# A change to a kernel

A Trainium2 kernel in raw Bass. Each change is traced through the code before it is run; then its result is given, and at the end why.

## The inputs

From the reference program:

~~~python
kernel_name = 'mk_early_fusion_d1_tok_img1024_r4_ef8edb'
~~~

The reference program's inputs, by name, type and shape:

~~~text
x: float32 [8, 3, 96, 96]
txt: float32 [8, 128, 256]
L0_tok_W: float32 [256, 768]
L0_tok_b: float32 [256]
L0_tok_pos_embd: float32 [1, 36, 256]
L0_attn_Wq: float32 [256, 256]
L0_attn_bq: float32 [256]
L0_attn_Wk: float32 [256, 256]
L0_attn_bk: float32 [256]
L0_attn_Wv: float32 [256, 256]
L0_attn_bv: float32 [256]
L0_attn_Wo: float32 [256, 256]
L0_attn_bo: float32 [256]
L0_attn_Wqs: float32 [3, 16]
L0_attn_bqs: float32 [3]
L0_attn_Wks: float32 [3, 16]
L0_attn_bks: float32 [3]
L0_attn_Wvs: float32 [3, 16]
L0_attn_bvs: float32 [3]
L0_attn_temp: float32 []
L0_ffn_Wg: float32 [256, 8]
L0_ffn_bg: float32 [8]
L0_ffn_W1: float32 [8, 256, 1024]
L0_ffn_b1: float32 [8, 1024]
L0_ffn_W2: float32 [8, 1024, 256]
L0_ffn_b2: float32 [8, 256]
~~~

## The kernel

This version passes the check below. Parts that the changes do not touch are left out, as marked.

~~~python
from contextlib import ExitStack
import numpy as np
import concourse.bass as bass
from concourse import mybir
F32 = mybir.dt.float32
F32R = mybir.dt.float32r
I32 = mybir.dt.int32
ACT = mybir.ActivationFunctionType
ALU = mybir.AluOpType
AX = mybir.AxisListType
B, NIMG, NTXT, D, H, HD = 8, 36, 128, 256, 16, 16
PATCH, CH, IMG = 16, 3, 96
PD = CH * PATCH * PATCH
T = NIMG + NTXT
C = T // 2
NBLK = 2 * B
NTOK = B * T
E, HID = 8, 1024
P = 128
SLOTS = 128
TILES = (NTOK - E) // SLOTS + E
G = 4
DC = D // P
KC = PD // P
HC = HID // P
EB = 3
EPS = 1e-5
CONST = {}
SMALL = {}
def _columns(table, *items):
    at = 0
    for name, width in items:
        table[name] = (at, at + width)
        at += width
    return at
CONST_W = _columns(CONST, ("ident", P), ("before", P), ("iota", P), ("sel", G * P), ("restart", P),
                   ("tile_start", 32), ("full", P), ("tokid", NBLK), ("backward", E))
SMALL_W = _columns(SMALL, ("bq", 2), ("bk", 2), ("bv", 2), ("bk_rows", G), ("bqs_rows", 1),
                   ("bks_rows", 1), ("bvs_rows", 1), ("temp", 1), ("b1", E * HC), ("wg", DC * E))
def host_constants():
    c = np.zeros((P, CONST_W), np.float32)
    def put(name, value):
        a, b = CONST[name]
        c[:value.shape[0], a:b] = value.reshape(value.shape[0], b - a)
    put("ident", np.eye(P, dtype=np.float32))
    put("before", np.triu(np.ones((P, P), np.float32), 1))
    put("iota", np.tile(np.arange(P, dtype=np.float32), (P, 1)))
    sel = np.zeros((P, G, P), np.float32)
    for h in range(H):
        for k in range(3):
            row = 32 * (h % 4) + HD + k
            sel[3 * h + k, h // 4, row] = 1.0
            sel[64 + 3 * h + k, h // 4, row] = -1.0
    put("sel", sel)
    restart = np.ones((P, E, NBLK), np.float32)
    restart[:, :, 0] = 0.0
    put("restart", restart)
    put("tile_start", np.tile(SLOTS * np.arange(32, dtype=np.float32), (P, 1)))
    put("full", np.ones((P, P), np.float32))
    tok = C * np.arange(NBLK, dtype=np.float32)[None, :] + np.arange(P, dtype=np.float32)[:, None] - NTOK
    put("tokid", tok)
    put("backward", np.tile(E - np.arange(E, dtype=np.float32), (P, 1)))
    return c
def program(nc, patches, tok_wt, tok_b, pos3, txt, const, small, wq, wk, wv, wk_pad, wv_t, wo_t, wo_pad, mq, ma, mb,
            bo, bg, w1, w2, b2, out):
    x2_dram = nc.dram_tensor("normed_rows", [NTOK + 1, D], F32).ap()
    h2_dram = nc.dram_tensor("residual_rows", [NTOK + 1, D], F32).ap()
    out_rows = out.rearrange("b t d -> (b t) d")
    with ExitStack() as ctx:
        def sb(name, shape, dt=F32, scope=ctx):
            return scope.enter_context(nc.sbuf_tensor(name, shape, dt))
        def sem(name):
            return ctx.enter_context(nc.semaphore(name))
        pair01 = ctx.enter_context(nc.psum_tensor("bank01", [P, 2, 512], F32))
        pair23 = ctx.enter_context(nc.psum_tensor("bank23", [P, 2, 512], F32))
        bank = [pair01[:, 0, :], pair01[:, 1, :], pair23[:, 0, :], pair23[:, 1, :]]
        bank += [ctx.enter_context(nc.psum_tensor(f"bank{i}", [P, 512], F32)) for i in range(4, 8)]
# ... lines 78 to 84 left out
        with ExitStack() as st:
# ... lines 86 to 88 left out
            tokb_s = sb("tokb_s", [EB * NIMG, D], F32, st)
            emb = sb("emb", [EB * NIMG, 3, D], F32, st)
            wq_s = sb("wq_s", [P, 2, D], F32, st)
            wk_s = sb("wk_s", [P, 2, D], F32, st)
            wv_s = sb("wv_s", [P, 2, D], F32, st)
            wkp_s = sb("wkp_s", [P, DC, 512], F32, st)
            wvt_s = sb("wvt_s", [P, DC, D], F32, st)
            wot_s = sb("wot_s", [P, 2, D], F32, st)
            bv_cols = sb("bv_cols", [P, 2, C], F32, st)
            mq_s = sb("mq_s", [P, D], F32, st)
            ma_s = sb("ma_s", [P, 2, P], F32, st)
            mb_s = sb("mb_s", [P, 2, P], F32, st)
            bo_s = sb("bo_s", [C, D], F32, st)
        W1s = sb("W1s", [P, E, DC, HID])
        with ExitStack() as at:
            wqh, wql = (sb(n, [P, DC, 512], F32R, at) for n in ("wqh", "wql"))
            wkh, wkl = (sb(n, [P, DC, 512], F32R, at) for n in ("wkh", "wkl"))
            wch, wcl = (sb(n, [P, DC, 2, P], F32R, at) for n in ("wch", "wcl"))
            wvh, wvl = (sb(n, [P, DC, D], F32R, at) for n in ("wvh", "wvl"))
            wo_s = sb("wo_s", [P, G, D], F32, at)
            sel_r = sb("sel_r", [P, G, P], F32R, at)
            qbias = sb("qbias", [P, G], F32, at)
            cbias = sb("cbias", [P, 2], F32, at)
            obias = sb("obias", [C, D], F32, at)
            xhat = sb("xhat", [P, 2, D], F32, at)
            xth, xtl = (sb(n, [P, DC, T], F32R, at) for n in ("xth", "xtl"))
            crossa = sb("crossa", [P, T], F32, at)
            prod = sb("prod", [P, T], F32, at)
            prodh, prodl = (sb(n, [P, T], F32R, at) for n in ("prodh", "prodl"))
            qh, ql = (sb(n, [P, 2, G, T], F32R, at) for n in ("qh", "ql"))
            kh, kl = (sb(n, [P, G, T], F32R, at) for n in ("kh", "kl"))
            kbh, kbl = (sb(n, [P, 2, G, 4, T], F32R, at) for n in ("kbh", "kbl"))
            V = sb("V", [P, 2, 2, H, 32], F32, at)
            mx = sb("mx", [C, 8, 2, 2], F32, at)
            pr = sb("pr", [P, 4, 2, 2, T], F32, at)
            prt = sb("prt", [P, 4, 2, T], F32, at)
            den = sb("den", [P, T], F32, at)
            rden = sb("rden", [P, T], F32, at)
            AO = sb("AO", [P, G, T], F32, at)
        W2s = sb("W2s", [P, E, HC, D])
        X2 = sb("X2", [C, NBLK, D])
        x2t = sb("x2t", [P, 2, 4, C])
        bg_s = sb("bg_s", [C, E])
        b2_s = sb("b2_s", [P, E, D])
        lg = sb("lg", [C, NBLK, E])
# ... lines 134 to 145 left out
        base = sb("base", [P, E])
# ... lines 147 to 165 left out
        Y = sb("Y", [P, D])
        def con(name, rows=P):
            a, b = CONST[name]
            return cst[0:rows, a:b]
        def smal(name):
            a, b = SMALL[name]
            return sml[:, a:b]
        ident = con("ident")
        ld_pat, ld_const, ld_txt, ld_small, ld_w, ld_img = (sem(n) for n in (
            "ld_pat", "ld_const", "ld_txt", "ld_small", "ld_w", "ld_img"))
# ... lines 176 to 180 left out
        parts_hi, parts_done = sem("parts_hi"), sem("parts_done")
# ... lines 182 to 189 left out
        t_ps, prt_ok, pv_ps = sem("t_ps"), sem("prt_ok"), sem("pv_ps")
        den_ok, rden_ok, ao_ok = sem("den_ok"), sem("rden_ok"), sem("ao_ok")
        o_ps, hb_ok, h_ok = sem("o_ps"), sem("hb_ok"), sem("h_ok")
        dve_step, aggr1, v_zero, bv_spread = sem("dve_step"), sem("aggr1"), sem("v_zero"), sem("bv_spread")
        hot_ok, rank_ps, slots_hot, slots_ps, lgsub_ok, ex_ok = (sem(n) for n in (
            "hot_ok", "rank_ps", "slots_hot", "slots_ps", "lgsub_ok", "ex_ok"))
        x2_ok, g_ps, g_ok, lg_ps = sem("x2_ok"), sem("g_ps"), sem("g_ok"), sem("lg_ps")
        ids_ok, et_ok = sem("ids_ok"), sem("et_ok")
        gx_in, gh_in, sc_out = sem("gx_in"), sem("gh_in"), sem("sc_out")
        tx_ps, tx_ok, l1_ps, z_ok, zt_ps, silu_ok, b1_ok, l2_ps, y1_ok, y_ok = (sem(n) for n in (
            "tx_ps", "tx_ok", "l1_ps", "z_ok", "zt_ps", "silu_ok", "b1_ok", "l2_ps", "y1_ok", "y_ok"))
        NW = 11
        PARTS = [(0, 80), (80, C)]
        def first(b):
            return isinstance(b, int) and b == 0
        def few(b):
            return isinstance(b, int) and b < 2
        def piece_bank(pb, piece_):
            alone = {"x": 0, "cross": 1, "q0": 2, "q1": 3, "k0": 4, "k1": 5, "v": 7}
            shared = {"x": 6, "cross": 7, "q0": 6, "k0": 7, "k1": 6, "q1": 6, "v": 7}
            return bank[(alone if first(pb) else shared)[piece_]]
        def kb_count(b, u):
            return 64 * (b - u) + 128
        block = ctx.enter_context(nc.Block())
        @block.sync
        def _(sp):
            sp.dma_start(pat_s[:, :, :], patches.rearrange("(k p) n -> p k n", p=P)).then_inc(ld_pat, 16)
            sp.dma_start(tokw_s[:, :, :], tok_wt.rearrange("(k p) e -> p k e", p=P)).then_inc(ld_pat, 16)
            sp.dma_start(pos_s[:, :], pos3).then_inc(ld_pat, 16)
            sp.dma_start(tokb_s[:, :], tok_b.partition_broadcast(EB * NIMG)).then_inc(ld_pat, 16)
            for a, b in ((NIMG, 68), (68, C)):
                sp.dma_start(Hs[a:b, 0:NBLK:2, :],
                             txt[:, a - NIMG:b - NIMG, :].rearrange("b p d -> p b d")).then_inc(ld_txt, 16)
            for a, b in PARTS:
                sp.dma_start(Hs[a:b, 1:NBLK:2, :],
                             txt[:, C - NIMG + a:C - NIMG + b, :].rearrange("b p d -> p b d")).then_inc(ld_txt, 16)
            sp.dma_start(cst[:, :], const).then_inc(ld_const, 16)
            sp.dma_start(sml[:, :], small).then_inc(ld_small, 16)
            for dst, src in ((wq_s, wq), (wk_s, wk), (wv_s, wv)):
                sp.dma_start(dst[:, :, :], src.rearrange("(k p) e -> p k e", p=P)).then_inc(ld_w, 16)
            for dst, src in ((wkp_s, wk_pad), (wvt_s, wv_t), (wot_s, wo_t)):
                sp.dma_start(dst[:, :, :], src.rearrange("(k p) e -> p k e", p=P)).then_inc(ld_w, 16)
            sp.dma_start(wo_s[:, :, :], wo_pad.rearrange("(k p) e -> p k e", p=P)).then_inc(ld_w, 16)
            sp.dma_start(mq_s[:, :], mq).then_inc(ld_w, 16)
            sp.dma_start(ma_s[:, :, :], ma).then_inc(ld_w, 16)
            sp.dma_start(mb_s[:, :, :], mb).then_inc(ld_w, 16)
            sp.dma_start(bo_s[:, :], bo.partition_broadcast(C)).then_inc(ld_w, 16)
            for b in range(B):
                m, k = b // EB, b % EB
                if k == 0:
                    sp.wait_ge(emb_done, m + 1)
                sp.dma_start(Hs[0:NIMG, 2 * b, :], emb[NIMG * k:NIMG * (k + 1), m, :]).then_inc(ld_img, 16)
            def k_blocks(pb, u):
                sp.wait_ge(kh_ok, 2 * pb + 2)
                for j in range(4):
                    sp.dma_start(kbh[32 * j:32 * j + 32, u, :, j, :].bitcast(F32),
                                 kh[32 * j:32 * j + 32, :, :].bitcast(F32)).then_inc(kb_ok[u], 16)
                sp.wait_ge(kl_ok, 2 * pb + 2)
                for j in range(4):
                    sp.dma_start(kbl[32 * j:32 * j + 32, u, :, j, :].bitcast(F32),
                                 kl[32 * j:32 * j + 32, :, :].bitcast(F32)).then_inc(kb_ok[u], 16)
# ... lines 251 to 275 left out
        def _(pe):
            mm = nc.tensor.matmul
            pe.wait_ge(ld_pat, 64)
            for m in range(3):
# ... lines 280 to 283 left out
                last.then_inc(emb_ps, 1)
            pe.wait_ge(ld_w, 16 * NW)
            pe.wait_ge(ld_small, 16)
            for d in range(DC):
# ... lines 288 to 304 left out
            def passes(out_ap, w_hi, w_lo, x_hi, x_lo, more=False):
                terms = [(w, x, d) for w, x in ((w_hi, x_hi), (w_lo, x_hi), (w_hi, x_lo)) for d in range(DC)]
                for n, (w, x, d) in enumerate(terms):
                    last = mm(out_ap, w(d), x(d), start=(n == 0), stop=(not more and n == len(terms) - 1))
                return last
            def turn_x(pb):
                pe.wait_ge(xhat_ok, pb + 1)
                if not few(pb):
                    pe.wait_ge(ql_ok, 2 * pb)
                for c in range(2):
                    for d in range(DC):
                        last = nc.tensor.transpose(piece_bank(pb, "x")[:, P * (2 * d + c):P * (2 * d + c) + P],
                                                   xhat[:, c, P * d:P * d + P], ident)
                last.then_inc(xt_ps, 1)
            def cross_operands(pb):
                pe.wait_ge(xtl_ok, pb + 1)
                if not first(pb):
                    pe.wait_ge(v_ok, pb)
                for x in range(2):
                    last = passes(piece_bank(pb, "cross")[:, T * x:T * x + T], lambda d: wch[:, d, x, :], lambda d: wcl[:, d, x, :],
                                  lambda d: xth[:, d, :], lambda d: xtl[:, d, :])
                last.then_inc(cr_ps, 1)
            def out_projection(ob):
                pe.wait_ge(ao_ok, G * ob + G)
                if isinstance(ob, int) and ob == B - 1:
                    pe.wait_ge(h_ok, B - 1)
                elif isinstance(ob, int) and ob == B - 2:
                    pe.wait_ge(v_ok, B)
                else:
                    pe.wait_ge(kl_ok, 2 * ob + 5)
                for c in range(2):
                    for g in range(G):
                        last = mm(bank[7][0:C, D * c:D * c + D], AO[:, g, C * c:C * c + C], wo_s[:, g, :],
                                  start=(g == 0), stop=(g == G - 1))
                last.then_inc(o_ps, 1)
            def q_groups(pb, half):
                if half == 1 and not first(pb):
                    pe.wait_ge(kl_ok, 2 * pb + 2)
                for x in range(2):
                    g = 2 * half + x
                    last = passes(piece_bank(pb, f"q{half}")[:, T * x:T * x + T], lambda d: wqh[:, d, P * g:P * g + P],
                                  lambda d: wql[:, d, P * g:P * g + P], lambda d: xth[:, d, :], lambda d: xtl[:, d, :])
                last.then_inc(q_ps, 1)
            def k_groups(pb, half):
                if half == 1 and not first(pb):
                    pe.wait_ge(ql_ok, 2 * pb + 1)
                if half == 0:
                    pe.wait_ge(prods_ok, pb + 1)
                for x in range(2):
                    g = 2 * half + x
                    o = piece_bank(pb, f"k{half}")[:, T * x:T * x + T]
                    passes(o, lambda d: wkh[:, d, P * g:P * g + P], lambda d: wkl[:, d, P * g:P * g + P],
                           lambda d: xth[:, d, :], lambda d: xtl[:, d, :], more=True)
                    mm(o, sel_r[:, g, :], prodh[:, :], start=False, stop=False)
                    last = mm(o, sel_r[:, g, :], prodl[:, :], start=False, stop=True)
                last.then_inc(k_ps, 1)
            def v_rows(pb):
                if not few(pb):
                    pe.wait_ge(h_ok, pb - 1)
                for c in range(2):
                    last = passes(piece_bank(pb, "v")[0:C, D * c:D * c + D], lambda d: xth[:, d, C * c:C * c + C],
                                  lambda d: xtl[:, d, C * c:C * c + C], lambda d: wvh[:, d, :], lambda d: wvl[:, d, :])
                last.then_inc(v_ps, 1)
            def piece(k, pb):
                if k == 0:
                    turn_x(pb)
                elif k == 1:
                    cross_operands(pb)
                elif k == 2:
                    q_groups(pb, 0)
                elif k in (3, 4):
                    k_groups(pb, k - 3)
                elif k == 5:
                    if not few(pb):
                        out_projection(pb - 2)
                elif k == 6:
                    q_groups(pb, 1)
                else:
                    v_rows(pb)
            def scores(b, u, p):
                if p == 0:
                    pe.wait_ge(kb_ok[u], kb_count(b, u))
                if not (isinstance(b, int) and b == 0 and p == 0):
                    pe.wait_ge(sub_ok, 8 * b + p)
                g, j = p // 2, 2 * (p % 2)
                for c in range(2):
                    for n, (q, kb) in enumerate(((qh, kbh), (ql, kbh), (qh, kbl))):
                        last = mm(bank[c][0:C, 0:2 * T], q[:, u, g, C * c:C * c + C], kb[:, u, g, j:j + 2, :],
                                  start=(n == 0), stop=(n == 2))
                last.then_inc(s_ps, 1)
            def turn_probs(b, p):
                pe.wait_ge(exp_ok, 8 * b + p + 1)
                if not (isinstance(b, int) and b == 0 and p == 0):
                    pe.wait_ge(prt_ok, 8 * b + p)
                for x in range(2):
                    for k in range(2):
                        for c in range(2):
                            at_ = P * (2 * k + c)
                            last = nc.tensor.transpose(bank[2 + x][0:C, at_:at_ + P],
                                                       pr[:, p % 4, c, x, C * k:C * k + C], ident)
                last.then_inc(t_ps, 1)
            def weigh_values(b, u, p):
                g = p // 2
                if p == 0:
                    pe.wait_ge(v_ok, b + 1)
                if p % 2 == 0 and not (isinstance(b, int) and b == 0 and g < 2):
                    pe.wait_ge(ao_ok, G * b + g - 1)
                pe.wait_ge(prt_ok, 8 * b + p + 1)
                for h in (2 * p, 2 * p + 1):
                    j = h % 4
                    for k in range(2):
                        last = mm(bank[4 + g % 2][32 * j:32 * j + 32, 0:T], V[:, u, k, h, :], prt[:, h % 4, k, :],
                                  start=(k == 0), stop=(k == 1))
                last.then_inc(pv_ps, 1)
            def batch(b, u, project=True):
                for s in range(8):
                    scores(b, u, s)
                    tb, tu, tp = (b, u, s - 2) if s >= 2 else (b - 1, 1 - u, s + 6)
                    if s >= 2 or not first(b):
                        turn_probs(tb, tp)
                    if project:
                        piece(s, b + 1)
                    elif s == 5:
                        out_projection(b - 1)
                    if s >= 2 or not first(b):
                        weigh_values(tb, tu, tp)
            pe.wait_ge(parts_done, 1)
            pe.wait_ge(pads_zero, 1)
            for k in range(8):
                piece(k, 0)
            batch(0, 0)
            with pe.Fori(0, (B - 2) // 2) as i:
                batch(2 * i + 1, 1)
                batch(2 * i + 2, 0)
            batch(B - 1, 1, project=False)
            for p in (6, 7):
                turn_probs(B - 1, p)
                weigh_values(B - 1, 1, p)
            out_projection(B - 1)
            def turn_rows(q):
                pe.wait_ge(x2_ok, 2 * q + 2)
                if q >= 2:
                    pe.wait_ge(g_ok, q - 1)
                for x in range(2):
                    for d in range(DC):
                        n = 2 * x + d
                        last = nc.tensor.transpose(bank[q % 2][:, C * n:C * n + C], X2[:, 2 * q + x, P * d:P * d + P],
                                                   ident[0:C, 0:C])
                last.then_inc(g_ps, 1)
            def gate(q):
                pe.wait_ge(g_ok, q + 1)
                for x in range(2):
                    blk = 2 * q + x
                    for d in range(DC):
                        last = mm(bank[2][0:C, E * blk:E * blk + E], x2t[:, q % 2, 2 * x + d, :],
                                  smal("wg")[:, E * d:E * d + E], start=(d == 0), stop=(d == DC - 1))
                last.then_inc(lg_ps, 1)
# ... lines 462 to 468 left out
            mm(bank[3][0:C, 0:E * NBLK], con("full", C)[:, 0:C], earlier[:, :, :], start=False, stop=True)
            mm(bank[4][:, 0:E], con("full", C), upto[:, :, NBLK - 1], start=True, stop=True).then_inc(rank_ps, 1)
            pe.wait_ge(slots_hot, 1)
            for blk in range(NBLK):
# ... lines 473 to 475 left out
            def turn_tile(t):
                pe.wait_ge(gx_in, 16 * t + 16)
                for d in range(DC):
                    last = nc.tensor.transpose(bank[6][:, P * d:P * d + P], gx[:, P * d:P * d + P], ident)
                last.then_inc(tx_ps, 1)
            def first_product(t, e):
                pe.wait_ge(tx_ok, t + 1)
                for n in range(2):
                    for d in range(DC):
                        last = mm(bank[n][:, :], xt[:, d, :], W1s[:, bass.ds(e, 1), d, 512 * n:512 * n + 512],
                                  start=(d == 0), stop=(d == DC - 1))
                    last.then_inc(l1_ps, 1)
            def turn_hidden(t):
                pe.wait_ge(z_ok, 2 * t + 2)
                for k in range(HC):
                    last = nc.tensor.transpose(bank[2 + k // 4][:, P * (k % 4):P * (k % 4) + P], z[:, P * k:P * k + P], ident)
                    if k % 4 == 3:
                        last.then_inc(zt_ps, 1)
            def second_product(t, e):
                pe.wait_ge(silu_ok, HC * t + HC)
                if not first(t):
                    pe.wait_ge(y1_ok, t)
                for k in range(HC):
                    last = mm(bank[4][:, 0:D], ht[:, k, :], W2s[:, bass.ds(e, 1), k, :], start=(k == 0), stop=(k == HC - 1))
                last.then_inc(l2_ps, 1)
            def expert(t):
                return pe.value_load(et[0:1, bass.ds(t, 1)], min_val=0, max_val=E - 1)
# ... lines 503 to 519 left out
        def _(act):
# ... lines 521 to 523 left out
            def high_x(pb):
                act.wait_ge(xt_ps, pb + 1)
                fn(xth[:, :, :].rearrange("p d (c t) -> p (d c) t", c=2),
                   piece_bank(pb, "x")[:, :].rearrange("p (n t) -> p n t", t=P)[:, :, 0:C], ACT.Copy).then_inc(xth_ok, 1)
            def cross_a(pb):
                act.wait_ge(cr_ps, pb + 1)
                fn(crossa[:, :], piece_bank(pb, "cross")[:, 0:T], ACT.Identity, bias=cbias[:, 0:1]).then_inc(cra_ok, 1)
            def high_q(pb, u, half):
                act.wait_ge(q_ps, 2 * pb + half + 1)
                for x in range(2):
                    g = 2 * half + x
                    last = fn(qh[:, u, g, :], piece_bank(pb, f"q{half}")[:, T * x:T * x + T], ACT.Identity, bias=qbias[:, g:g + 1])
                last.then_inc(qh_ok, 1)
            def high_k(pb, u, half):
                if half == 0 and not first(pb):
                    act.wait_ge(kb_ok[1 - u], kb_count(pb - 1, 1 - u))
                act.wait_ge(k_ps, 2 * pb + half + 1)
                for x in range(2):
                    g = 2 * half + x
                    last = fn(kh[:, g, :], piece_bank(pb, f"k{half}")[:, T * x:T * x + T], ACT.Identity,
                              bias=smal("bk_rows")[:, g:g + 1])
                last.then_inc(kh_ok, 1)
            def values(pb, u):
                act.wait_ge(v_ps, pb + 1)
                fn(V[0:C, u, :, :, 0:HD], piece_bank(pb, "v")[0:C, :].rearrange("p (k h f) -> p k h f", k=2, h=H),
                   ACT.Copy).then_inc(v_ok, 1)
            def piece(k, pb, u):
                if k == 0:
                    high_x(pb)
                elif k == 1:
                    cross_a(pb)
                elif k in (2, 6):
                    high_q(pb, u, k // 4)
                elif k in (3, 4):
                    high_k(pb, u, k - 3)
                elif k == 7:
                    values(pb, u)
            def copy_turned(b, p):
                act.wait_ge(t_ps, 8 * b + p + 1)
                if not (isinstance(b, int) and b == 0 and p < 2):
                    act.wait_ge(pv_ps, 8 * b + p - 1)
                r = 2 * (p % 2)
                fn(prt[0:C, r:r + 2, :, :].rearrange("p h k (c t) -> p h (k c) t", c=2),
                   pair23[0:C, :, :].rearrange("p h (n t) -> p h n t", t=P)[:, :, :, 0:C], ACT.Copy).then_inc(prt_ok, 1)
            def exps(b, p):
                act.wait_ge(sub_ok, 8 * b + p + 1)
                w = pr[0:C, p % 4, :, :, :]
                fn(w, w, ACT.Exp).then_inc(exp_ok, 1)
            def batch(b, u, project=True):
                for s in range(8):
                    if s >= 2:
                        copy_turned(b, s - 2)
                    elif not first(b):
                        copy_turned(b - 1, s + 6)
                    exps(b, s)
                    if project:
                        piece(s, b + 1, 1 - u)
# ... lines 581 to 601 left out
            def copy_tile(t):
                act.wait_ge(tx_ps, t + 1)
                if not first(t):
                    act.wait_ge(l1_ps, 2 * t)
                fn(xt[:, :, :], bank[6][:, 0:D].rearrange("p (d t) -> p d t", t=P), ACT.Copy).then_inc(tx_ok, 1)
            def silu(t):
                act.wait_ge(b1_ok, t + 1)
                for k in range(HC):
                    if k % 4 == 0:
                        act.wait_ge(zt_ps, 2 * t + k // 4 + 1)
                    fn(ht[:, k, :], bank[2 + k // 4][:, P * (k % 4):P * (k % 4) + P], ACT.Silu,
                       bias=b1c[:, k:k + 1]).then_inc(silu_ok, 1)
# ... lines 614 to 621 left out
        def _(dve):
# ... lines 623 to 632 left out
            for i in range(2):
                last = v.tensor_scalar(bv_cols[:, i, :], con("full")[:, 0:C], smal("bv")[:, i:i + 1], None, ALU.mult)
            last.then_inc(bv_spread, 1)
            dve.wait_ge(ld_w, 16 * NW)
            temp = smal("temp")
            v.tensor_copy(wkh[:, :, :], wkp_s[:, :, :]).then_inc(parts_hi, 1)
            v.tensor_copy(wvh[:, :, :], wvt_s[:, :, :]).then_inc(parts_hi, 1)
            v.tensor_copy(sel_r[:, :, :], con("sel").rearrange("p (g n) -> p g n", g=G)).then_inc(parts_hi, 1)
            dve.wait_ge(fold_ps, 1)
            for d in range(DC):
                v.tensor_scalar(wqh[:, d, :], bank[3 + d][:, :], temp, None, ALU.mult).then_inc(parts_hi, 1)
            v.tensor_copy(wch[:, :, :, :], bank[5][:, :].rearrange("p (d x n) -> p d x n", d=DC, x=2)).then_inc(parts_hi, 1)
            v.tensor_scalar(qbias[:, :], bank[6][:, 0:G], smal("bqs_rows"), temp, ALU.add, ALU.mult)
            v.tensor_tensor(cbias[:, 0:1], bank[6][:, 4:5], smal("bks_rows"), ALU.add)
            v.tensor_tensor(cbias[:, 1:2], bank[6][:, 5:6], smal("bvs_rows"), ALU.add)
            v.tensor_tensor(obias[:, :], bank[7][0:C, 0:D], bo_s[:, :], ALU.add)
            dve.wait_ge(parts_hi, 6)
            v.tensor_tensor(wkl[:, :, :], wkp_s[:, :, :], wkh[:, :, :].bitcast(F32), ALU.subtract)
            v.tensor_tensor(wvl[:, :, :], wvt_s[:, :, :], wvh[:, :, :].bitcast(F32), ALU.subtract)
# ... lines 652 to 655 left out
            def row_stats(round_):
# ... lines 657 to 665 left out
                dve.wait_ge(sd_done, round_)
                v.reciprocal(rstd[:, :], sd[:, :]).then_inc(rstd_done, 1)
                dve.wait_ge(rstd_done, round_)
            dve.wait_ge(ld_txt, 64)
            dve.wait_ge(ld_img, 16 * B)
            row_stats(1)
            def normed(pb):
                if not first(pb):
                    dve.wait_ge(xt_ps, pb)
                for c in range(2):
                    blk = 2 * pb + c
                    last = v.tensor_scalar(xhat[0:C, c:c + 1, :], Hs[:, bass.ds(blk, 1), :], mv[:, bass.ds(blk, 1), 0],
                                           rstd[:, bass.ds(blk, 1)], ALU.subtract, ALU.mult)
                last.then_inc(xhat_ok, 1)
            def low_x(pb):
                dve.wait_ge(xth_ok, pb + 1)
                v.tensor_tensor(xtl[:, :, :].rearrange("p d (c t) -> p (d c) t", c=2),
                                piece_bank(pb, "x")[:, :].rearrange("p (n t) -> p n t", t=P)[:, :, 0:C],
                                xth[:, :, :].bitcast(F32).rearrange("p d (c t) -> p (d c) t", c=2),
                                ALU.subtract).then_inc(xtl_ok, 1)
            def cross_products(pb):
                dve.wait_ge(cra_ok, pb + 1)
                v.scalar_tensor_tensor(prod[:, :], piece_bank(pb, "cross")[:, T:2 * T], cbias[:, 1:2], crossa[:, :],
                                       ALU.add, ALU.mult).then_inc(prod_ok, 1)
            def low_q(pb, u, half):
                dve.wait_ge(qh_ok, 2 * pb + half + 1)
                for x in range(2):
                    g = 2 * half + x
                    last = v.scalar_tensor_tensor(ql[:, u, g, :], piece_bank(pb, f"q{half}")[:, T * x:T * x + T], qbias[:, g:g + 1],
                                                  qh[:, u, g, :].bitcast(F32), ALU.add, ALU.subtract)
                last.then_inc(ql_ok, 1)
            def low_k(pb, u, half):
                if half == 0 and not first(pb):
                    dve.wait_ge(kb_ok[1 - u], kb_count(pb - 1, 1 - u))
                dve.wait_ge(kh_ok, 2 * pb + half + 1)
                for x in range(2):
                    g = 2 * half + x
                    last = v.scalar_tensor_tensor(kl[:, g, :], piece_bank(pb, f"k{half}")[:, T * x:T * x + T],
                                                  smal("bk_rows")[:, g:g + 1], kh[:, g, :].bitcast(F32),
                                                  ALU.add, ALU.subtract)
                last.then_inc(kl_ok, 1)
            def add_out(ob):
                dve.wait_ge(hb_ok, ob + 1)
                dve.wait_ge(o_ps, ob + 1)
                rows = Hs[:, bass.ds(2 * ob, 2), :]
                v.tensor_tensor(rows, bank[7][0:C, :].rearrange("p (c d) -> p c d", c=2), rows, ALU.add).then_inc(h_ok, 1)
            def piece(k, pb, u):
                if k == 0:
                    low_x(pb)
                elif k == 1:
                    cross_products(pb)
                elif k == 5:
                    if not few(pb):
                        add_out(pb - 2)
                elif k in (2, 6):
                    low_q(pb, u, k // 4)
                elif k in (3, 4):
                    low_k(pb, u, k - 3)
            def find_max(b, p):
                dve.wait_ge(s_ps, 8 * b + p + 1)
                v.tensor_reduce(mx[:, p, :, :], scored, AX.X, ALU.max).then_inc(mx_ok, 1)
            def shift(b, p):
                if not (isinstance(b, int) and b == 0 and p < 4):
                    dve.wait_ge(t_ps, 8 * b + p - 3)
                dve.wait_ge(mx_ok, 8 * b + p + 1)
                v.tensor_tensor(pr[0:C, p % 4, :, :, :], scored, mx[:, p, :, :].unsqueeze(3).to_broadcast([C, 2, 2, T]),
                                ALU.subtract).then_inc(sub_ok, 1)
            scored = pair01[0:C, :, 0:2 * T].rearrange("p c (h t) -> p c h t", h=2)
            def take_sums(g):
                v.stream_shuffle(den[:, :], bank[4 + g % 2][:, 0:T], [16 + (i % 16) for i in range(32)]).then_inc(den_ok, 1)
            def normalise(b, g):
                dve.wait_ge(den_ok, G * b + g + 1)
                v.reciprocal(rden[:, :], den[:, :]).then_inc(rden_ok, 1)
                if g == 0 and not first(b):
                    dve.wait_ge(o_ps, b)
                dve.wait_ge(rden_ok, G * b + g + 1)
                v.tensor_tensor(AO[:, g, :], bank[4 + g % 2][:, 0:T], rden[:, :], ALU.mult).then_inc(ao_ok, 1)
            def batch(b, u, project=True, norm_next=True):
                for s in range(8):
                    find_max(b, s)
                    complete = s in (4, 6) or (s in (0, 2) and not first(b))
                    of, g = (b, s // 2 - 2) if s >= 4 else (b - 1, s // 2 + 2)
                    if complete:
                        take_sums(g)
                    shift(b, s)
                    if complete:
                        normalise(of, g)
                    if s == 6 and project and norm_next:
                        normed(b + 2)
                    if project:
                        piece(s, b + 1, 1 - u)
                    elif s == 5:
                        add_out(b - 1)
            dve.wait_ge(pads_zero, 1)
            normed(0)
            for k in range(8):
                piece(k, 0, 0)
                if k == 0:
                    normed(1)
            batch(0, 0)
            with dve.Fori(0, (B - 2) // 2 - 1) as i:
                batch(2 * i + 1, 1)
                batch(2 * i + 2, 0)
            batch(B - 3, 1)
            batch(B - 2, 0, norm_next=False)
            batch(B - 1, 1, project=False)
            for g in (2, 3):
                dve.wait_ge(pv_ps, 8 * (B - 1) + 2 * g + 2)
                take_sums(g)
                normalise(B - 1, g)
            add_out(B - 1)
            count = [0]
            def link(ins):
                count[0] += 1
                ins.then_inc(dve_step, 1)
                dve.wait_ge(dve_step, count[0])
            dve.wait_ge(h_ok, B)
            row_stats(2)
            for blk in range(NBLK):
                v.tensor_scalar(X2[:, blk, :], Hs[:, blk, :], mv[:, blk, 0:1], rstd[:, blk:blk + 1],
                                ALU.subtract, ALU.mult).then_inc(x2_ok, 1)
            dve.wait_ge(ld_b2, 32)
            dve.wait_ge(lg_ps, NBLK // 2)
# ... lines 789 to 798 left out
            link(v.tensor_tensor_scan(upto[:, :, :].rearrange("p e b -> p (e b)"), con("restart", C),
                                      onehot[:, :, :].rearrange("p e b -> p (e b)"), 0.0, ALU.mult, ALU.add))
# ... lines 801 to 820 left out
            v.tensor_tensor(slot_hot[:, :, :], con("iota", C).unsqueeze(1).to_broadcast([C, NBLK, SLOTS]),
                            slot_of[:, :].unsqueeze(2).to_broadcast([C, NBLK, SLOTS]), ALU.is_equal)
            link(v.tensor_tensor(tile_hot[:, :, 0, :], con("iota", C)[:, 0:TILES].unsqueeze(1).to_broadcast([C, NBLK, TILES]),
                                 tile_of[:, :].unsqueeze(2).to_broadcast([C, NBLK, TILES]), ALU.is_equal))
            link(v.tensor_tensor(tile_hot[:, :, 1, :], tile_hot[:, :, 0, :],
                                 wtop[:, :].unsqueeze(2).to_broadcast([C, NBLK, TILES]), ALU.mult))
            v.tensor_tensor(tile_hot[:, :, 0, :], tile_hot[:, :, 0, :],
                            con("tokid", C).unsqueeze(2).to_broadcast([C, NBLK, TILES]), ALU.mult).then_inc(slots_hot, 1)
            link(v.tensor_tensor(et_cmp[:, :, :], tiles_upto[0:1, :].unsqueeze(1).to_broadcast([1, TILES, E]),
                                 con("iota", 1)[:, 0:TILES].unsqueeze(2).to_broadcast([1, TILES, E]), ALU.is_le))
# ... lines 831 to 835 left out
            def expert(t):
                return dve.value_load(et[0:1, bass.ds(t, 1)], min_val=0, max_val=E - 1)
            def tile_bias(t, e):
                if not first(t):
                    dve.wait_ge(silu_ok, HC * t)
                v.tensor_copy(b1c[:, :].unsqueeze(1), smal("b1").rearrange("p (e k) -> p e k", e=E)[:, bass.ds(e, 1), :]).then_inc(b1_ok, 1)
            def copy_hidden(t):
                if not first(t):
                    dve.wait_ge(zt_ps, 2 * t)
                for n in range(2):
                    dve.wait_ge(l1_ps, 2 * t + n + 1)
                    v.tensor_copy(z[:, 512 * n:512 * n + 512], bank[n][:, :]).then_inc(z_ok, 1)
            def finish(t, e):
                dve.wait_ge(l2_ps, t + 1)
                if not first(t):
                    dve.wait_ge(y_ok, t)
                v.tensor_tensor(y1[:, :].unsqueeze(1), bank[4][:, 0:D].unsqueeze(1), b2_s[:, bass.ds(e, 1), :], ALU.add).then_inc(y1_ok, 1)
                dve.wait_ge(gh_in, 16 * t + 16)
                if not first(t):
                    dve.wait_ge(sc_out, 16 * t)
                dve.wait_ge(y1_ok, t + 1)
                v.scalar_tensor_tensor(Y[:, :], y1[:, :], wslot[:, bass.ds(t, 1)], gh[:, :], ALU.mult, ALU.add).then_inc(y_ok, 1)
            dve.wait_ge(et_ok, 1)
            dve.wait_ge(ids_ok, 1)
# ... lines 860 to 867 left out
        def _(pool):
# ... lines 869 to 875 left out
            pool.wait_ge(v_zero, 1)
            g.memset(V[0:C, :, :, :, HD:32], 1.0).then_inc(pads_zero, 1)
            def parts_of_products(pb):
                pool.wait_ge(prod_ok, pb + 1)
                g.tensor_tensor(prodh[:, :], prod[:, :], con("full")[:, 0:1].to_broadcast([P, T]), ALU.mult).then_inc(prodh_ok, 1)
                pool.wait_ge(prodh_ok, pb + 1)
                g.tensor_tensor(prodl[:, :], prod[:, :], prodh[:, :].bitcast(F32), ALU.subtract).then_inc(prods_ok, 1)
            def add_out_bias(b):
                rows = Hs[:, bass.ds(2 * b, 2), :]
                g.tensor_tensor(rows, rows, obias[:, :].unsqueeze(1).to_broadcast([C, 2, D]), ALU.add).then_inc(hb_ok, 1)
# ... lines 886 to 895 left out
            def gather_normed(t):
                g.indirect_dma_start(out=gx[:, :], out_offset=None, in_=x2_dram,
                                     in_offset=bass.IndirectOffsetOnAxis(ap=ids[:, t:t + 1], axis=0)).then_inc(gx_in, 16)
            def gather_residual(t):
                g.indirect_dma_start(out=gh[:, :], out_offset=None, in_=h2_dram,
                                     in_offset=bass.IndirectOffsetOnAxis(ap=ids[:, t:t + 1], axis=0)).then_inc(gh_in, 16)
            def scatter(t):
                pool.wait_ge(y_ok, t + 1)
                g.indirect_dma_start(out=out_rows, out_offset=bass.IndirectOffsetOnAxis(ap=ids[:, t:t + 1], axis=0),
                                     in_=Y[:, :], in_offset=None, bounds_check=NTOK - 1, oob_is_err=False).then_inc(sc_out, 16)
# ... lines 906 to 917 left out
def kernel(x, txt, L0_tok_W, L0_tok_b, L0_tok_pos_embd, L0_attn_Wq, L0_attn_bq, L0_attn_Wk, L0_attn_bk, L0_attn_Wv,
# ... lines 919 to 923 left out
    wq, wk, wv, wo = (np.asarray(w) for w in (L0_attn_Wq, L0_attn_Wk, L0_attn_Wv, L0_attn_Wo))
    n = IMG // PATCH
    patches = np.asarray(x).reshape(B, CH, n, PATCH, n, PATCH).transpose(1, 3, 5, 0, 2, 4).reshape(PD, B * NIMG)
    wk_pad = np.zeros((D, H, 32), f)
    wk_pad[:, :, :HD] = wk.T.reshape(D, H, HD)
    wo_pad = np.zeros((H, 32, D), f)
    wo_pad[:, :HD] = wo.T.reshape(H, HD, D)
    mq = np.zeros((8, HD, 8, 32), f)
    ma = np.zeros((2, 8, HD, P), f)
    mb = np.zeros((2, 8, HD, P), f)
# ... lines 934 to 950 left out
    small = np.zeros((P, SMALL_W), f)
# ... lines 952 to 958 left out
    ):
        a, b = SMALL[name]
        small[:, a:b] = value
    arrays = {
        "patches": patches, "tok_wt": np.asarray(L0_tok_W).T, "tok_b": np.asarray(L0_tok_b),
        "pos3": np.concatenate([np.asarray(L0_tok_pos_embd)[0]] * EB), "txt": np.asarray(txt),
        "const": host_constants(), "small": small, "wq": wq, "wk": wk, "wv": wv,
        "wk_pad": wk_pad.reshape(D, 512), "wv_t": wv.T, "wo_t": wo.T, "wo_pad": wo_pad.reshape(512, D),
        "mq": mq.reshape(P, D), "ma": ma.reshape(2, P, P).transpose(1, 0, 2), "mb": mb.reshape(2, P, P).transpose(1, 0, 2),
        "bo": np.asarray(L0_attn_bo), "bg": np.asarray(L0_ffn_bg), "w1": np.asarray(L0_ffn_W1),
        "w2": np.asarray(L0_ffn_W2), "b2": np.asarray(L0_ffn_b2),
    }
    arrays = {k: np.ascontiguousarray(a) for k, a in arrays.items()}
    nc = bacc.Bacc("TRN2", target_bir_lowering=False, num_devices=1)
    args = {k: nc.dram_tensor(f"in_{k}", a.shape, mybir.dt.from_np(a.dtype), kind="ExternalInput").ap()
            for k, a in arrays.items()}
    out = nc.dram_tensor("out_0", (B, T, D), F32, kind="ExternalOutput").ap()
    program(nc, out=out, **args)
    r = run_bass_kernel_spmd(nc, [{f"in_{k}": a for k, a in arrays.items()}], core_ids=[0])
    return r.results[0]["out_0"]
~~~

## The check

Each version is built for the chip and then run in the instruction-level simulator with its race detector on. The run must end, and the outputs must be finite and agree with the reference within bounds. A version can fail by a data race, a semaphore race, a deadlock, NaN or inf, wrong values, a read of memory that it has not written, or a refusal by the build. The simulator fills memory that was never written with NaN and refuses most reads of bytes that still belong to an earlier tile.

## Change 1, to the kernel above

~~~diff
--- before.py
+++ after.py
@@ -124,7 +124,7 @@
             prt = sb("prt", [P, 4, 2, T], F32, at)
             den = sb("den", [P, T], F32, at)
             rden = sb("rden", [P, T], F32, at)
-            AO = sb("AO", [P, G, T], F32, at)
+            AO = sb("AO", [P, 2, G, T], F32, at)
         W2s = sb("W2s", [P, E, HC, D])
         X2 = sb("X2", [C, NBLK, D])
         x2t = sb("x2t", [P, 2, 4, C])
@@ -324,7 +324,7 @@
                     last = passes(piece_bank(pb, "cross")[:, T * x:T * x + T], lambda d: wch[:, d, x, :], lambda d: wcl[:, d, x, :],
                                   lambda d: xth[:, d, :], lambda d: xtl[:, d, :])
                 last.then_inc(cr_ps, 1)
-            def out_projection(ob):
+            def out_projection(ob, u):
                 pe.wait_ge(ao_ok, G * ob + G)
                 if isinstance(ob, int) and ob == B - 1:
                     pe.wait_ge(h_ok, B - 1)
@@ -334,7 +334,7 @@
                     pe.wait_ge(kl_ok, 2 * ob + 5)
                 for c in range(2):
                     for g in range(G):
-                        last = mm(bank[7][0:C, D * c:D * c + D], AO[:, g, C * c:C * c + C], wo_s[:, g, :],
+                        last = mm(bank[7][0:C, D * c:D * c + D], AO[:, u, g, C * c:C * c + C], wo_s[:, g, :],
                                   start=(g == 0), stop=(g == G - 1))
                 last.then_inc(o_ps, 1)
             def q_groups(pb, half):
@@ -365,7 +365,7 @@
                     last = passes(piece_bank(pb, "v")[0:C, D * c:D * c + D], lambda d: xth[:, d, C * c:C * c + C],
                                   lambda d: xtl[:, d, C * c:C * c + C], lambda d: wvh[:, d, :], lambda d: wvl[:, d, :])
                 last.then_inc(v_ps, 1)
-            def piece(k, pb):
+            def piece(k, pb, u):
                 if k == 0:
                     turn_x(pb)
                 elif k == 1:
@@ -376,7 +376,7 @@
                     k_groups(pb, k - 3)
                 elif k == 5:
                     if not few(pb):
-                        out_projection(pb - 2)
+                        out_projection(pb - 2, u)
                 elif k == 6:
                     q_groups(pb, 1)
                 else:
@@ -423,15 +423,15 @@
                     if s >= 2 or not first(b):
                         turn_probs(tb, tp)
                     if project:
-                        piece(s, b + 1)
+                        piece(s, b + 1, 1 - u)
                     elif s == 5:
-                        out_projection(b - 1)
+                        out_projection(b - 1, 1 - u)
                     if s >= 2 or not first(b):
                         weigh_values(tb, tu, tp)
             pe.wait_ge(parts_done, 1)
             pe.wait_ge(pads_zero, 1)
             for k in range(8):
-                piece(k, 0)
+                piece(k, 0, 0)
             batch(0, 0)
             with pe.Fori(0, (B - 2) // 2) as i:
                 batch(2 * i + 1, 1)
@@ -440,7 +440,7 @@
             for p in (6, 7):
                 turn_probs(B - 1, p)
                 weigh_values(B - 1, 1, p)
-            out_projection(B - 1)
+            out_projection(B - 1, 1)
             def turn_rows(q):
                 pe.wait_ge(x2_ok, 2 * q + 2)
                 if q >= 2:
@@ -733,23 +733,23 @@
             scored = pair01[0:C, :, 0:2 * T].rearrange("p c (h t) -> p c h t", h=2)
             def take_sums(g):
                 v.stream_shuffle(den[:, :], bank[4 + g % 2][:, 0:T], [16 + (i % 16) for i in range(32)]).then_inc(den_ok, 1)
-            def normalise(b, g):
+            def normalise(b, u, g):
                 dve.wait_ge(den_ok, G * b + g + 1)
                 v.reciprocal(rden[:, :], den[:, :]).then_inc(rden_ok, 1)
-                if g == 0 and not first(b):
-                    dve.wait_ge(o_ps, b)
+                if g == 0 and not few(b):
+                    dve.wait_ge(o_ps, b - 1)
                 dve.wait_ge(rden_ok, G * b + g + 1)
-                v.tensor_tensor(AO[:, g, :], bank[4 + g % 2][:, 0:T], rden[:, :], ALU.mult).then_inc(ao_ok, 1)
+                v.tensor_tensor(AO[:, u, g, :], bank[4 + g % 2][:, 0:T], rden[:, :], ALU.mult).then_inc(ao_ok, 1)
             def batch(b, u, project=True, norm_next=True):
                 for s in range(8):
                     find_max(b, s)
                     complete = s in (4, 6) or (s in (0, 2) and not first(b))
-                    of, g = (b, s // 2 - 2) if s >= 4 else (b - 1, s // 2 + 2)
+                    of, of_u, g = (b, u, s // 2 - 2) if s >= 4 else (b - 1, 1 - u, s // 2 + 2)
                     if complete:
                         take_sums(g)
                     shift(b, s)
                     if complete:
-                        normalise(of, g)
+                        normalise(of, of_u, g)
                     if s == 6 and project and norm_next:
                         normed(b + 2)
                     if project:
@@ -772,7 +772,7 @@
             for g in (2, 3):
                 dve.wait_ge(pv_ps, 8 * (B - 1) + 2 * g + 2)
                 take_sums(g)
-                normalise(B - 1, g)
+                normalise(B - 1, 1, g)
             add_out(B - 1)
             count = [0]
             def link(ins):
~~~

### Trace

1. Diff by hunk.
   - `AO` goes from `[P, G, T]` to `[P, 2, G, T]` in scope `at`.
   - `out_projection(ob, u)` reads `AO[:, u, g, ...]` into `bank[7]`.
   - PE `piece` takes `u` and passes it on at k == 5.
   - PE `batch` passes `1 - u` to `piece` and `out_projection`; the prologue passes 0 and the tail passes 1.
   - `normalise(b, u, g)` writes `AO[:, u, g, :]`, and its wait changes from `o_ps >= b` (except b = 0) to `o_ps >= b - 1` (except b < 2).
   - DVE `batch` computes `of_u`; the tail calls `normalise(B - 1, 1, g)`.

2. Do the slots agree between writer and reader? DVE `batch(0, 0)` at s = 4, 6 writes slot 0, g = 0, 1. `batch(1, 1)` at s = 0, 2 has `of = 0`, `of_u = 1 - 1 = 0`, g = 2, 3. PE `batch(1, 1)` at s = 5 calls `piece(5, 2, 0)`, then `out_projection(0, 0)`. Middle trip: `batch(4, 0)` projects ob = 3 with u = 1, and DVE wrote batch 3 with u = 1. Last: `batch(7, 1, project=False)` projects 6 with u = 0, and the tail projects 7 with u = 1. All match.

3. Is every projected byte written? The projection waits `ao_ok >= G * ob + G`. For ob = 0 this is 4, which the g = 3 multiply raises. For ob = 7 it is 32, which the tail's `normalise(B - 1, 1, 3)` raises. Each multiply covers `[P, T]` of one g, so all four g of the slot are filled before the read.

4. Does the weaker wait protect reuse of a slot? Batch b writes the slot that batch b - 2 used, and projection of ob = b - 2 raises `o_ps` to b - 1. For b = 2 the wait is 1 and projection 0 has ended; for b = 7 it is 6 and projection 5 has ended. In the loop b = 2*i + 1, so i = 0 gives a wait for 0, which is already met; slot 1 has no earlier reader then. `dve.wait_ge(o_ps, b - 1)` stands before the multiply with g = 0, and the later g follow it on the queue.

5. Did the old wait also order something else? It held DVE at s = 4 of batch b until PE had done s = 5. For bank 7, k0 of pb = b + 1 is read by `low_k` at s = 3, and the projection waits `kl_ok >= 2 * ob + 5`, with ob = b - 1, that is 2 * pb + 1. `add_out` itself waits `o_ps >= ob + 1`, and `v_rows` waits `h_ok >= pb - 1`. The tail projection waits `h_ok >= B - 1`; that of B - 2 waits `v_ok >= B`. Bank 7 needs nothing from the removed wait.

6. Banks 4 and 5: `weigh_values` waits `ao_ok >= G * b + g - 1` when p is even. For b = 3, g = 0 this is 11, so group 2 of batch 2 has been read out. The count and order of `ao_ok` increments are unchanged. `den` and `rden` keep their own `den_ok` and `rden_ok` waits. No cycle is added, since the only changed wait asks for an earlier event.

7. Operands: the multiply still has one PSUM tensor input, one SBUF input and an SBUF output on VectorE; the matmul still takes its stationary operand from SBUF with a unit inner step. Both are legal forms.

8. Does the extra half of `AO` fit? It adds 4 * 164 * 4 = 2624 bytes per partition. The large buffers alive with it can be added, with T = 164, C = 82. Scope `at` before the change:
   - `wqh, wql, wkh, wkl`: 4 * 4096 = 16384.
   - `wch, wcl, wvh, wvl`: 4 * 2048 = 8192, running 24576.
   - `wo_s` 4096, `sel_r` 2048: 30720.
   - `qbias` 16, `cbias` 8, `obias` 1024, `xhat` 2048: 33816.
   - `xth, xtl` 2624; `crossa, prod, prodh, prodl` 2624: 39064.
   - `qh, ql` 10496; `kh, kl` 5248: 54808.
   - `kbh, kbl` 2 * 20992 = 41984: 96792.
   - `V` 8192, `mx` 128: 105112.
   - `pr` 10496, `prt` 5248, `den, rden` 1312: 122168.
   - `AO` 2624: 124792.

9. What lives outside `at` at the same time? `W1s` is 8 * 2 * 1024 * 4 = 65536, entered before `at` in the outer scope: 190328. The declarations in lines 78 to 84 are left out, but the uses fix the least sizes. `Hs` holds `NBLK` blocks of D on C rows: 16384, loaded at the start and read by the second `row_stats`: 206712. `cst` covers 384 + 512 + 128 + 32 + 128 + 16 + 8 = 1208 columns, 4832 bytes: 211544. `sml` covers 14 + 64 + 16 = 94 columns, 376 bytes: 211920. `mv` (two values per block, at least 128) and `rstd` (64) serve both norms: 212112, about 212176 with an `sd` of 64.

10. Can scope `st` or a later scope lower that sum? `st` is closed before `W1s` is allocated, so its roughly 37 KB lie under `W1s` and are not counted. `W2s` and what follows come after `at` closes and reuse its range; they do not lower the peak within `at`. `Hs`, `cst` and `sml` are used both in attention and in the expert part, so none can share bytes with `at`.

11. Against the limit: the Trainium skill's SBUF page gives 224 KiB active per partition less 16 KiB of DMA-descriptor scratch, about 208 KiB, which is 212992 bytes. Before the change the sum is about 212176, leaving roughly 816 bytes, consistent with a version that builds. After it, the sum is about 212176 + 2624 = 214800, over by roughly 1808. Even without `mv`, `rstd` and `sd`, 211920 + 2624 = 214544 is over. Padding could only raise this.

12. Weighing: slot parity, the reuse wait, bank 7 and the tail all close, so no race, hang or wrong value follows from the new indexing. The space sum does not close. Allocation comes before any run, so that fault is met first and on every schedule. The remaining doubt is the exact usable size, which the skill states as approximate. The forecast is that the build finds no space for a buffer in scope `at`.

Verdict before the run: the build refuses it (chance of passing: 7 in 100).

### Result

The version was refused by the build.

~~~text
AssertionError: ran out of SBUF while allocating tensor AO (dt.float32[128, 2, 4, 164]); need 5248B, have 2768B (base=226576, top=229344)
  line 976, in kernel: program(nc, out=out, **args)
  line 127, in program: AO = sb("AO", [P, 2, G, T], F32, at)
  line 71, in sb: return scope.enter_context(nc.sbuf_tensor(name, shape, dt))
~~~

## Trying a fix

Steps 8, 9 and 11 of the trace found this fault, with a sum slightly off. The message asks 5248B for `AO` and has 2768B, so 2480B are missing. Halving the ring `pr` from four slots to two frees 5248B while `AO` keeps both full slots.

~~~diff
--- before.py
+++ after.py
@@ -121,5 +121,5 @@
             V = sb("V", [P, 2, 2, H, 32], F32, at)
             mx = sb("mx", [C, 8, 2, 2], F32, at)
-            pr = sb("pr", [P, 4, 2, 2, T], F32, at)
+            pr = sb("pr", [P, 2, 2, 2, T], F32, at)
             prt = sb("prt", [P, 4, 2, T], F32, at)
             den = sb("den", [P, T], F32, at)
@@ -402,5 +402,5 @@
                             at_ = P * (2 * k + c)
                             last = nc.tensor.transpose(bank[2 + x][0:C, at_:at_ + P],
-                                                       pr[:, p % 4, c, x, C * k:C * k + C], ident)
+                                                       pr[:, p % 2, c, x, C * k:C * k + C], ident)
                 last.then_inc(t_ps, 1)
             def weigh_values(b, u, p):
@@ -568,5 +568,5 @@
             def exps(b, p):
                 act.wait_ge(sub_ok, 8 * b + p + 1)
-                w = pr[0:C, p % 4, :, :, :]
+                w = pr[0:C, p % 2, :, :, :]
                 fn(w, w, ACT.Exp).then_inc(exp_ok, 1)
             def batch(b, u, project=True):
@@ -726,8 +726,8 @@
                 v.tensor_reduce(mx[:, p, :, :], scored, AX.X, ALU.max).then_inc(mx_ok, 1)
             def shift(b, p):
-                if not (isinstance(b, int) and b == 0 and p < 4):
-                    dve.wait_ge(t_ps, 8 * b + p - 3)
+                if not (isinstance(b, int) and b == 0 and p < 2):
+                    dve.wait_ge(t_ps, 8 * b + p - 1)
                 dve.wait_ge(mx_ok, 8 * b + p + 1)
-                v.tensor_tensor(pr[0:C, p % 4, :, :, :], scored, mx[:, p, :, :].unsqueeze(3).to_broadcast([C, 2, 2, T]),
+                v.tensor_tensor(pr[0:C, p % 2, :, :, :], scored, mx[:, p, :, :].unsqueeze(3).to_broadcast([C, 2, 2, T]),
                                 ALU.subtract).then_inc(sub_ok, 1)
             scored = pair01[0:C, :, 0:2 * T].rearrange("p c (h t) -> p c h t", h=2)
~~~

With 8016B free, `AO` fits and leaves 2768B. `shift(b, p)` now waits for `turn_probs` of pair p - 2, which PE issues directly after `scores(b, p)` and which needs only earlier exponentials and copies, so no cycle forms. Eight pairs keep the parity across batches. The remaining risk is a left-out line that clears the pad rows of `pr` by slot number, or a later buffer whose bytes now meet the shifted `prt`, `den` or `AO`. Chance of passing: 86 in 100.

The patched version passed the check.

The run confirms that halving `pr` makes room for both slots of `AO` and that the tighter `t_ps` wait neither races nor deadlocks in the check; the patched version was not run on a chip. The patch cures the fault. It gives up two of the four `pr` slots: `shift(b, p)` must now wait for the transposes of pair p - 2 instead of p - 4. The forecast's worry about pad rows and later buffers rested on left-out lines, and the check found no fault there.

## Why change 1 failed

The deciding rule, that all tensors alive at once must fit under the top, comes from the message. `AO` is the last tensor of scope `at`, allocated while `W1s` and the rest of `at` are alive; only scope `st` has closed. Before the change the single-slot `AO` fitted there with 144 bytes to spare.

On a chip. The build refuses this version, so no program exists and nothing reaches a chip.

The trace in hindsight. The forecast was right. Steps 8 to 11 decided it: the listed buffers recount to 124792 for scope `at` and 212176 in all with the old `AO`. Step 11 is false in its margins. "leaving roughly 816 bytes" is 144, and "over by roughly 1808" is 2480; both miss by 672. It compared against 212992, while the message shows a top of 229344 and does not say what the 226576 bytes below `AO` include. Steps 9 and 10 rested partly on left-out lines: `Hs`, `cst`, `sml`, `mv`, `rstd` and `sd` were sized from their uses, and `sd` was a guess. The result settles that `AO` does not fit, but not how much of the space below it holds tensors. The patched version keeps the slot indexing and the `o_ps` wait that steps 2 to 6 cleared, and it passed.

To carry over. When a change makes an SBUF tensor larger, add up in bytes everything alive at that allocation and at each later one made while the tensor lives, outer scopes and columns of constant tables included, and compare the growth with the space left. A sum that lands within a few hundred bytes of the limit should allow for small tensors not counted.
